# Scaling prologue: row sums moved to the Activation engine, and cross-partition maxima done through PE transposes instead of GpSimd all-reduces

A Trainium2 kernel in raw Bass, reviewed for correctness before it was run.

## The reference

~~~python
import numpy as np
import jax
import jax.numpy as jnp
def _softmax(x, axis=-1):
    return jax.nn.softmax(x, axis=axis)
def _gelu(x):
    return jax.nn.gelu(x, approximate=True)
def _silu(x):
    return jax.nn.silu(x)
def _sigmoid(x):
    return jax.nn.sigmoid(x)
def _layernorm(x, axis=-1, eps=1e-05):
    m = jnp.mean(x, axis=axis, keepdims=True)
    v = jnp.var(x, axis=axis, keepdims=True)
    return (x - m) / jnp.sqrt(v + eps)
def _scatter_add(tgt, idx, src, axis=0):
    return tgt.at[idx].add(src)
def _segment_sum(src, seg, n):
    return jax.ops.segment_sum(src, seg, n)
kernel_name = 'mk_seq_postln_d1_jaxref_r4_864b27'
def setup_inputs(seed: int=0):
    np.random.seed(seed)
    _w = jnp.asarray
    def _L0_attn_setup():
        import jax, jax.numpy as jnp
        import numpy as np
        B, L, DM = (4, 512, 256)
        key = jax.random.key(seed)
        ks = jax.random.split(key, 13)
        n = lambda k, shape, s=1.0: jax.random.normal(k, shape, dtype=jnp.float32) * s
        W_SCALE = 0.02
        K_SCALE = 0.02
        return {'u': n(ks[0], (B, L, DM)), 'Wq': n(ks[1], (DM, DM), W_SCALE), 'bq': n(ks[2], (DM,), W_SCALE), 'Wk': n(ks[3], (DM, DM), W_SCALE), 'bk': n(ks[4], (DM,), W_SCALE), 'Wv': n(ks[5], (DM, DM), W_SCALE), 'bv': n(ks[6], (DM,), W_SCALE), 'k_kernel': n(ks[7], (DM, L), K_SCALE), 'k_D': n(ks[8], (DM,)), 'ssm_kernel': n(ks[9], (DM, L), K_SCALE), 'D': n(ks[10], (DM,)), 'Wo': n(ks[11], (DM, DM), W_SCALE), 'bo': n(ks[12], (DM,), W_SCALE)}
    _L0_attn_in = _L0_attn_setup()
    def _L0_ffn_setup():
        import jax, jax.numpy as jnp
        import numpy as np
        import math
        BETA = 0.9
        THRESHOLD = 1.0
        NUM_STEPS = 5
        ALPHA = 2.0
        @jax.custom_vjp
        def spike_fn(u):
            return (u > 0).astype(u.dtype)
        def _spike_fwd(u):
            return (spike_fn(u), u)
        def _spike_bwd(u, g):
            s = jnp.pi / 2.0 * ALPHA * u
            return (g * (ALPHA / 2.0) / (1.0 + s * s),)
        spike_fn.defvjp(_spike_fwd, _spike_bwd)
        key = jax.random.key(seed)
        k1, k2, k3 = jax.random.split(key, 3)
        n_embd = 256
        x = jax.random.normal(k1, (4, 512, n_embd), dtype=jnp.float32)
        W_fc = jax.random.normal(k2, (4 * n_embd, n_embd), dtype=jnp.float32) / math.sqrt(n_embd)
        W_proj = jax.random.normal(k3, (n_embd, 4 * n_embd), dtype=jnp.float32) / math.sqrt(4 * n_embd)
        return {'x': x, 'W_fc': W_fc, 'W_proj': W_proj}
    _L0_ffn_in = _L0_ffn_setup()
    _d = {'L0_attn_u': _L0_attn_in['u'], 'L0_attn_Wq': _L0_attn_in['Wq'], 'L0_attn_bq': _L0_attn_in['bq'], 'L0_attn_Wk': _L0_attn_in['Wk'], 'L0_attn_bk': _L0_attn_in['bk'], 'L0_attn_Wv': _L0_attn_in['Wv'], 'L0_attn_bv': _L0_attn_in['bv'], 'L0_attn_k_kernel': _L0_attn_in['k_kernel'], 'L0_attn_k_D': _L0_attn_in['k_D'], 'L0_attn_ssm_kernel': _L0_attn_in['ssm_kernel'], 'L0_attn_D': _L0_attn_in['D'], 'L0_attn_Wo': _L0_attn_in['Wo'], 'L0_attn_bo': _L0_attn_in['bo'], 'L0_ffn_W_fc': _L0_ffn_in['W_fc'], 'L0_ffn_W_proj': _L0_ffn_in['W_proj']}
    _x0 = _d['L0_attn_u']
    _d['L0_attn_u'] = jax.random.normal(jax.random.fold_in(jax.random.key(seed), 1), (16, 512, 256), dtype=_x0.dtype)
    del _x0
    return _d
def reference(L0_attn_u, L0_attn_Wq, L0_attn_bq, L0_attn_Wk, L0_attn_bk, L0_attn_Wv, L0_attn_bv, L0_attn_k_kernel, L0_attn_k_D, L0_attn_ssm_kernel, L0_attn_D, L0_attn_Wo, L0_attn_bo, L0_ffn_W_fc, L0_ffn_W_proj):
    def _L0_attn_ref(u, Wq, bq, Wk, bk, Wv, bv, k_kernel, k_D, ssm_kernel, D, Wo, bo):
        import jax, jax.numpy as jnp
        import numpy as np
        B, L, DM = (4, 512, 256)
        Lseq = u.shape[1]
        fft_size = 2 * Lseq
        q = jnp.einsum('blh,dh->bdl', u, Wq) + bq[None, :, None]
        k = jnp.einsum('blh,dh->bdl', u, Wk) + bk[None, :, None]
        v = jnp.einsum('blh,dh->bdl', u, Wv) + bv[None, :, None]
        k_kernel_f = jnp.fft.rfft(k_kernel, n=fft_size)
        k_f = jnp.fft.rfft(k, n=fft_size)
        shift_k = jnp.fft.irfft(k_kernel_f[None] * k_f, n=fft_size)[..., :Lseq]
        k = shift_k + k_D[None, :, None] * k
        kv = k * v
        kv_f = jnp.fft.rfft(kv, n=fft_size)
        ssm_kernel_f = jnp.fft.rfft(ssm_kernel, n=fft_size)
        y = jnp.fft.irfft(kv_f * ssm_kernel_f[None], n=fft_size)[..., :Lseq]
        y = y + kv * D[None, :, None]
        y = y * q
        y = jnp.swapaxes(y, 1, 2)
        return jnp.einsum('blh,oh->blo', y, Wo) + bo
    def _L0_ffn_ref(x, W_fc, W_proj):
        import jax, jax.numpy as jnp
        import numpy as np
        import math
        BETA = 0.9
        THRESHOLD = 1.0
        NUM_STEPS = 5
        ALPHA = 2.0
        @jax.custom_vjp
        def spike_fn(u):
            return (u > 0).astype(u.dtype)
        def _spike_fwd(u):
            return (spike_fn(u), u)
        def _spike_bwd(u, g):
            s = jnp.pi / 2.0 * ALPHA * u
            return (g * (ALPHA / 2.0) / (1.0 + s * s),)
        spike_fn.defvjp(_spike_fwd, _spike_bwd)
        h = jnp.square(jax.nn.relu(jnp.einsum('bsd,fd->bsf', x, W_fc)))
        y = jnp.einsum('bsf,df->bsd', h, W_proj)
        def step(mem, _):
            reset = jax.lax.stop_gradient(spike_fn(mem - THRESHOLD))
            mem_new = BETA * mem + y - reset * THRESHOLD
            spk = spike_fn(mem_new - THRESHOLD)
            return (mem_new, spk)
        mem0 = jnp.zeros_like(y)
        _, spks = jax.lax.scan(step, mem0, None, length=NUM_STEPS)
        return jnp.sum(spks, axis=0) / NUM_STEPS
    x = L0_attn_u
    x = _layernorm(x + _L0_attn_ref(x, L0_attn_Wq, L0_attn_bq, L0_attn_Wk, L0_attn_bk, L0_attn_Wv, L0_attn_bv, L0_attn_k_kernel, L0_attn_k_D, L0_attn_ssm_kernel, L0_attn_D, L0_attn_Wo, L0_attn_bo), axis=-1)
    x = _layernorm(x + _L0_ffn_ref(x, L0_ffn_W_fc, L0_ffn_W_proj), axis=-1)
    return x
_drawn_inputs = setup_inputs
def setup_inputs(seed=0):
    import zlib
    import numpy as np
    out = dict(_drawn_inputs(seed))
    spreads = {}
    factors = {'L0_attn_bq': 8.0,
     'L0_attn_bk': 8.0,
     'L0_attn_bv': 8.0,
     'L0_attn_k_kernel': 5.25,
     'L0_attn_k_D': 2.704,
     'L0_attn_ssm_kernel': 5.227}
    for name, (base, spread) in spreads.items():
        noise = np.random.default_rng([zlib.crc32(name.encode()), seed]).standard_normal(out[name].shape)
        drawn = base * np.exp(spread * noise) if base else spread * noise
        out[name] = jnp.asarray(drawn.astype(out[name].dtype))
    for name, factor in factors.items():
        out[name] = (out[name] * factor).astype(out[name].dtype)
    return out
~~~

## The kernel before

This version passed the check below.

Parts that the change does not touch are left out, as marked.

~~~python
from contextlib import ExitStack
import concourse.bass as bass
from concourse import mybir
ALU = mybir.AluOpType
ACT = mybir.ActivationFunctionType
F32 = mybir.dt.float32
F16 = mybir.dt.float16
BF16 = mybir.dt.bfloat16
I32 = mybir.dt.int32
AX = mybir.AxisListType
P = 128
B, L, D, F = 16, 512, 256, 1024
NI = L // P
DT = D // P
FT = F // P
TOK = B * L
COL = NI * B
CH = 32
NC = D // CH
G = 8
GPC = CH // G
NG = D // G
HG = G // 2
HP = P // 2
QP = P // 4
ROWS = P + D * 2 * L
NCOPY = 16
SLICE = G * 2 * L
AHEAD = 8
NKP = 2 * AHEAD
NU = 8
UP = TOK // NU
BOTH = 4
PIECES = 2
EPS = 1e-5
X1S = 2.0 ** 10
cW, cK1, cK2, cF, cP, cH, cLK, cLV, cBK, cBV, cL1 = range(11)
NST = 11
def spike_thresholds():
# ... lines 40 to 60 left out
def build(nc, uT, u, wcat, wk_n, wv_n, bias, bo, k1, k2, kd1, kd2, woT, wfT, wpT, out):
    theta = spike_thresholds()
    STAIRS = 2 * len(theta)
    w16_dram = nc.dram_tensor("w16_dram", [P, NC, 2, DT * 3 * CH], F16, kind="Internal").ap()
    ksplit_dram = nc.dram_tensor("ksplit_dram", [2, D * 2 * L], F16, kind="Internal").ap()
    kpad_dram = nc.dram_tensor("kpad_dram", [2, NCOPY, ROWS], F16, kind="Internal").ap()
    with ExitStack() as ctx:
        def sb(name, shape, dt):
            return ctx.enter_context(nc.sbuf_tensor(name, shape, dt))
        def sem(name):
            return ctx.enter_context(nc.semaphore(name))
        qy = sb("qy", [P, D * COL], F32)
        ident = sb("ident", [P, P], F32)
        ident16 = sb("ident16", [P, P], BF16)
        part_max = sb("part_max", [P, 16], F32)
        all_max = sb("all_max", [P, 16], F32)
        u_maxima = sb("u_maxima", [P, NU + 2], F32)
        u_max = sb("u_max", [P, 1], F32)
        data_max = sb("data_max", [P, 4], F32)
        w_scale = sb("w_scale", [P, 6], F32)
        w_unscale = sb("w_unscale", [P, 6], F32)
        d_scale = sb("d_scale", [P, 3], F32)
        d_unscale = sb("d_unscale", [P, 3], F32)
        relu_scale = sb("relu_scale", [P, 1], F32)
        scratch = sb("scratch", [P, 16], F32)
        read_factor = sb("read_factor", [P, 8], F32)
        stair_at = sb("stair_at", [P, 8], F32)
        cell = sb("cell", [P, 2], F32)
        eps = sb("eps", [P, NI], F32)
        half_neg = sb("half_neg", [P, NI], F32)
        KB = 256
        arena = sb("arena", [P, 628 * KB // 4], F32)
        at = [0]
        def part(kb, dt, pattern=None, **dims):
            a = arena[:, int(at[0]):int(at[0] + kb * KB)]
            at[0] += kb * KB
            if dt != F32:
                a = a.bitcast(dt)
            return a.rearrange(pattern, **dims) if pattern else a
        u16 = part(64, F16, "p (a t n) -> p a t n", a=2, t=DT)
        kbuf = part(8, F32, "p (a b n) -> p a b n", a=GPC, b=GPC)
        vbuf = part(8, F32, "p (a b n) -> p a b n", a=GPC, b=GPC)
        kv = part(2, F32)
        wcur = part(0.75, F16, "p (a t n) -> p a t n", a=2, t=DT)
        wnext = part(0.75, F16, "p (a t n) -> p a t n", a=2, t=DT)
        kv16 = part(4, F16, "p (r a n) -> p r a n", r=2, a=2)
        k16 = part(2, F16, "p (a n) -> p a n", a=2)
        causal = part(0.25, F16)
        zeros = part(0.25, F16)
        bias_b = part(3, F32, "p (c s d) -> p c s d", c=NC, s=3)
        t_at = at[0]
        T = part(8 * 8, F16, "p (k c a n) -> p k c a n", k=8, c=HG, a=2)
        step_st = k16[:, 0, 0:P]
        at[0] = 0
        w16 = part(6, F16, "p (c a x) -> p c a x", c=NC, a=2)
        at[0] = t_at + 4 * 8 * KB
        k_st = part(8, F32, "p (c t n) -> p c t n", c=2, t=DT)
        ksplit = part(8, F16, "p (c t a n) -> p c t a n", c=2, t=DT, a=2)
        w_st = part(6, F32, "p (c x) -> p c x", c=NC)
        wn_st = part(4, F32, "p (c t n) -> p c t n", c=2, t=DT)
        kd_st = part(0.25, F32)[:, 0:2 * DT].rearrange("p (c t) -> p c t", c=2)
        at[0] = 0
        wf16 = part(8, F16, "p (a t n) -> p a t n", a=2, t=DT)
        wp16 = part(8, F16, "p (a t n) -> p a t n", a=2, t=FT)
        spread_max = part(0.5, F32)
        at[0] = 20 * KB
        stage_at = at[0]
        wf_st = part(8, F32, "p (t n) -> p t n", t=DT)
        wp_st = part(8, F32, "p (t n) -> p t n", t=FT)
        at[0] = stage_at
        h_square = part(8, F32, "p (r n) -> p r n", r=4)
        h16 = part(16, F16, "p (a f n) -> p a f n", a=2, f=FT)
        yT = part(4, F32, "p (t n) -> p t n", t=DT)
        wo = part(2, F32, "p (t n) -> p t n", t=DT)
        bo_b = part(1, F32)
        sum1 = part(4, F32, "p (i n) -> p i n", i=NI)
        u_bo = part(8, F32, "p (r i n) -> p r i n", r=2, i=NI)
        y_seq = part(8, F32, "p (r i n) -> p r i n", r=2, i=NI)
        x1 = part(8, F32, "p (r i n) -> p r i n", r=2, i=NI)
        x16 = part(8, F16, "p (r a t n) -> p r a t n", r=2, a=2, t=DT)
        relu_h = part(16, F32, "p (r n) -> p r n", r=FT)
        spike_count = part(2, BF16)
        x2 = part(4, F32, "p (i n) -> p i n", i=NI)
# ... lines 144 to 149 left out
        ps = ctx.enter_context(nc.psum_tensor("ps", [P, 8, 512], F32))
        PA = ps[:, 0:4, :]
        PAS = (PA, ps[:, 4:8, :])
        PC1 = ps[:, 4:6, :]
        PC2 = ps[:, 6:8, :]
        PT = ps[:, 0:2, :]
        PW = ps[:, 2:4, :]
        PN = PW.rearrange("p a (i n) -> p (a i) n", n=D)
        PH = ps[:, 4:6, :]
        PD = ps[:, 6:8, :]
        ld_k, ld_w, ld_b, ld_wf, ld_wp, ld_wo = (sem(n) for n in ("ld_k", "ld_w", "ld_b", "ld_wf", "ld_wp", "ld_wo"))
        ld_u = [sem(f"ld_u{n}") for n in range(NU)]
        id_zero, id_done, part_max_done, all_max_done = (
            sem(n) for n in ("id_zero", "id_done", "part_max_done", "all_max_done"))
        u_maxima_done, u_max_done, scales1, scale_u, scales2 = (
            sem(n) for n in ("u_maxima_done", "u_max_done", "scales1", "scale_u", "scales2"))
        part_max2_done, turned2, spread2, all_max2_done, scales3 = (
            sem(n) for n in ("part_max2_done", "turned2", "spread2", "all_max2_done", "scales3"))
        all_max2_read = sem("all_max2_read")
        vlink = sem("vlink")
        w_scaled, w_hi, w_lo, f_hi, f_lo = (sem(n) for n in ("w_scaled", "w_hi", "w_lo", "f_hi", "f_lo"))
        u_hi, u_lo, u_scaled, u_lo_pool = (sem(n) for n in ("u_hi", "u_lo", "u_scaled", "u_lo_pool"))
        kpad_zero, kpad_hi, kpad_lo, kpad_head, ksplit_out, w16_out = (
            sem(n) for n in ("kpad_zero", "kpad_hi", "kpad_lo", "kpad_head", "ksplit_out", "w16_out"))
        kpad_out = [sem(f"kpad_out{n}") for n in range(NKP)]
        t_in = [sem(f"t_in{n}") for n in range(4)]
        t2_in = [sem(f"t2_in{n}") for n in range(4)]
        t2_zero = sem("t2_zero")
        t_zero, c1_masked, c2_masked, c2_copied = (
            sem(n) for n in ("t_zero", "c1_masked", "c2_masked", "c2_copied"))
        c1_copied = [sem(f"c1_copied{n}") for n in range(2)]
        c1_half, c2_half, c2_widened, causal_done = (
            sem(n) for n in ("c1_half", "c2_half", "c2_widened", "causal_done"))
        ld_wcur, ld_wnext, wcur_ready = (sem(n) for n in ("ld_wcur", "ld_wnext", "wcur_ready"))
        proj, proj_read, keys_read, k_hi, k_lo = (sem(n) for n in ("proj", "proj_read", "keys_read", "k_hi", "k_lo"))
        kv_ready, kv_hi, kv_lo, y_ready = (sem(n) for n in ("kv_ready", "kv_hi", "kv_lo", "y_ready"))
# ... lines 186 to 201 left out
        GC = G * COL
        u_st = qy[:, :].rearrange("p (t n) -> p t n", t=DT)
        y_by_token = qy[:, :].rearrange("p (d i b) -> p i d b", d=D, i=NI)
        POOL_PIECES = (5, 7)
# ... lines 206 to 209 left out
        def group_in(buf, s):
            nth = s % GPC
            return buf[:, :, nth] if s % PAIR < GPC else buf[:, nth]
        def keys_of(s):
            return group_in(kbuf, s).rearrange("p q (m b) -> p q m b", b=4)
# ... lines 215 to 225 left out
        PAIR = 2 * GPC
# ... lines 227 to 234 left out
        def _(sp):
            for c, k in enumerate((k1, k2)):
                sp.dma_start(k_st[:, c], k.rearrange("(t p) n -> p t n", p=P)).then_inc(ld_k, 16)
            sp.dma_start(w_st, wcat).then_inc(ld_w, 16)
            for c, w in enumerate((wk_n, wv_n)):
                sp.dma_start(wn_st[:, c], w.rearrange("(t p) n -> p t n", p=P)).then_inc(ld_w, 16)
            for n in range(NU):
                sp.dma_start(u_st[:, :, n * UP:(n + 1) * UP],
                             uT.rearrange("(t p) n -> p t n", p=P)[:, :, n * UP:(n + 1) * UP]).then_inc(ld_u[n], 16)
            def spread(g):
                at, n = g * SLICE, SLICE // 16
                for conv in range(2):
                    src = ksplit_dram[conv, at:at + SLICE].rearrange("(r n) -> r n", n=n)
                    dst = kpad_dram[conv, :, P + at:P + at + SLICE].rearrange("k (r n) -> r k n", n=n)
                    sp.dma_start(dst, src.unsqueeze(1).to_broadcast([16, NCOPY, n])).then_inc(kpad_out[g % NKP], 16)
            def load_windows(conv, half, g):
                row = HG * 2 * L
# ... lines 252 to 260 left out
                else:
                    for n in range(PIECES):
                        sp.dma_start(windows1_of(g, half)[0:HP, n * c:(n + 1) * c].rearrange("p c a n -> p (c a n)"),
                                     bass.AP(first.tensor, first.offset + n * run,
                                             [[ROWS - HP // NCOPY, NCOPY], [-1, HP // NCOPY], [1, run]])
                                     ).then_inc(t_in[g % 2 * 2 + half], 16)
            def load_w(chunk, dst, done):
                sp.dma_start(dst.rearrange("p a t x -> p (a t x)"),
                             w16_dram[:, chunk:chunk + 1].rearrange("p c a x -> p (c a x)")).then_inc(done, 16)
            sp.wait_ge(w16_out, 16)
            load_w(0, wcur, ld_wcur)
# ... lines 272 to 289 left out
            def load_u(b, r):
                sp.dma_start(u_bo[:, r], u[bass.ds(b * NI, NI)].rearrange("i p n -> p i n")).then_inc(ld_u_seq[r], 16)
            for s in range(NG):
                chunk = s // GPC + 2
# ... lines 294 to 314 left out
            def store(b, r):
                sp.wait_ge(out_ready, b + 1)
                sp.dma_start(out[bass.ds(b * NI, NI)].rearrange("i p n -> p i n"), out_buf[:, r]).then_inc(stored[r], 16)
            def next_u(b, r):
                sp.wait_ge(sum1_ready, b - 1)
# ... lines 320 to 328 left out
            store(B - 3, 1)
            store(B - 2, 0)
            store(B - 1, 1)
            for r in range(2):
                sp.wait_ge(stored[r], 16 * (B // 2))
        @block.scalar
        def _(act):
            for c, d in enumerate((kd1, kd2)):
                act.dma_start(kd_st[:, c], d.rearrange("(t p) -> p t", p=P),
                              allow_slow_non_contiguous=True).then_inc(ld_k, 16)
            act.dma_start(bias_b.rearrange("p c s d -> p (c s d)"), bias.partition_broadcast(P)).then_inc(ld_b, 16)
            def as_pairs(dst, src):
                return dst.bitcast(F32), src.bitcast(F32)
            act.wait_ge(id_done, 2)
            nc.scalar.activation(*as_pairs(causal, step_st), ACT.Copy).then_inc(causal_done, 1)
            act.wait_ge(scales1, 1)
            nc.scalar.activation(w_st, w_st, ACT.Copy, scale=w_scale[:, cW:cW + 1]).then_inc(w_scaled, 1)
            act.wait_ge(w_scaled, 1)
            nc.scalar.activation(w16[:, :, 0], w_st, ACT.Copy).then_inc(w_hi, 1)
            for c in range(2):
                nc.scalar.activation(k_st[:, c], k_st[:, c], ACT.Copy,
                                     scale=w_scale[:, cK1 + c:cK1 + c + 1]).then_inc(w_scaled, 1)
            for c in range(2):
                act.wait_ge(w_scaled, c + 2)
                nc.scalar.activation(ksplit[:, c, :, 0], k_st[:, c], ACT.Copy).then_inc(kpad_hi, 1)
            act.wait_ge(w_lo, 1)
            act.wait_ge(w_hi, 1)
            act.dma_start(w16_dram, w16).then_inc(w16_out, 16)
            act.wait_ge(kpad_lo, 2)
            act.wait_ge(kpad_hi, 2)
            for c in range(2):
                act.dma_start(ksplit_dram[c].rearrange("(t p n) -> p t n", p=P, t=DT),
                              ksplit[:, c].rearrange("p t a n -> p t (a n)")).then_inc(ksplit_out, 16)
            act.wait_ge(scale_u, 1)
            act.wait_ge(w16_out, 16)
            for n in range(NU):
                piece, hi = u_st[:, :, n * UP:(n + 1) * UP], u16[:, 0, :, n * UP:(n + 1) * UP]
                if n in POOL_PIECES:
# ... lines 367 to 403 left out
            def norm(half, i, r):
                src, dst = (sum1, x1[:, r]) if half == 0 else (x2, out_buf[:, r])
                act.wait_ge((shift1_ready, shift2_ready)[half], i + 1)
                for j in range(NI):
                    last = nc.scalar.activation(dst[:, j], src[:, j], ACT.Identity, bias=neg_mean[:, half, j:j + 1],
                                                scale=inv_root[:, half, j:j + 1])
                last.then_inc((x1_ready, out_ready)[half], 1)
# ... lines 411 to 421 left out
            HI_LAG = 3
# ... lines 423 to 461 left out
            norm(1, B - 1, 1)
        @block.gpsimd
        def _(pool):
            nc.gpsimd.memset(ident[:, :], 0.0).then_inc(id_zero, 1)
            nc.gpsimd.memset(zeros, 0.0).then_inc(kpad_zero, 1)
            nc.gpsimd.memset(step_st, 1.0).then_inc(id_zero, 1)
            nc.gpsimd.memset(half_neg[:, :], -0.5).then_inc(id_zero, 1)
            nc.gpsimd.memset(eps[:, :], EPS).then_inc(id_zero, 1)
            pool.wait_ge(id_zero, 4)
            nc.gpsimd.affine_select(out=ident[:, :], in_=ident[:, :], compare_op=ALU.not_equal, fill=1.0,
                                    base=0, pattern=[[-1, P]], channel_multiplier=1).then_inc(id_done, 1)
            nc.gpsimd.affine_select(out=step_st, in_=step_st, compare_op=ALU.is_ge, fill=0.0,
                                    base=0, pattern=[[1, P]], channel_multiplier=-1).then_inc(id_done, 1)
            pool.wait_ge(id_done, 1)
            nc.gpsimd.tensor_copy(ident16[:, :], ident[:, :]).then_inc(id_done, 1)
            pool.wait_ge(part_max_done, 1)
            nc.gpsimd.partition_all_reduce(all_max[:, 0:NST], part_max[:, 0:NST], P, bass.bass_isa.ReduceOp.max
                                           ).then_inc(all_max_done, 1)
            pool.wait_ge(w_hi, 1)
            nc.gpsimd.tensor_tensor(w16[:, :, 1], w_st, w16[:, :, 0], ALU.subtract).then_inc(w_lo, 1)
            for c in range(2):
                pool.wait_ge(kpad_hi, c + 1)
                nc.gpsimd.tensor_tensor(ksplit[:, c, :, 1], k_st[:, c], ksplit[:, c, :, 0], ALU.subtract
                                        ).then_inc(kpad_lo, 1)
            pool.wait_ge(u_maxima_done, 1)
            nc.gpsimd.partition_all_reduce(u_max[:, :], u_maxima[:, NU:NU + 1], P, bass.bass_isa.ReduceOp.max
                                           ).then_inc(u_max_done, 1)
            def k_part(s, g):
                pool.wait_ge(k_hi, g + 1)
                nc.gpsimd.tensor_tensor(by_quarter(k16[:, 1]), keys_of(s), by_quarter(k16[:, 0]),
                                        ALU.subtract).then_inc(k_lo, 1)
            def step(s, base, more):
                if not (isinstance(base, int) and base + s == NG - 1):
                    k_part(s + 1, base + s + 1)
                pool.wait_ge(kv_hi, base + s + 1)
                nc.gpsimd.tensor_tensor(kv16[:, s % 2, 1], kv, kv16[:, s % 2, 0], ALU.subtract).then_inc(kv_lo, 1)
            def split_u(n):
                pool.wait_ge(u_hi, n + 1)
                cols = slice(n * UP, (n + 1) * UP)
                nc.gpsimd.tensor_tensor(u16[:, 1, :, cols], u_st[:, :, cols], u16[:, 0, :, cols], ALU.subtract
                                        ).then_inc(u_lo_pool, 1)
            for n in POOL_PIECES:
                split_u(n)
            k_part(0, 0)
            phase1(pool, step)
            def gather(i, r):
                if not isinstance(i, int) or i >= 2:
                    pool.wait_ge(y_turned, i - 1)
                nc.gpsimd.tensor_copy(y_seq[:, r], y_by_token[:, :, :, bass.ds(i, 1)].rearrange("p i d b -> p i (d b)")
                                      ).then_inc(y_seq_ready, 1)
            def add_bo(i, r, nth):
                pool.wait_ge(ld_u_seq[r], 16 * nth)
                nc.gpsimd.tensor_tensor(u_bo[:, r], u_bo[:, r],
                                        bo_b[:, 0:D].unsqueeze(1).to_broadcast([P, NI, D]), ALU.add
                                        ).then_inc(u_bo_ready, 1)
            def h_part(i, f):
                pool.wait_ge(h_hi, i * FT + f + 1)
                nc.gpsimd.tensor_tensor(h16[:, 1, f], h_square[:, f % 4], h16[:, 0, f], ALU.subtract).then_inc(h_lo, 1)
            def root(half, i):
                pool.wait_ge((moments1_ready, moments2_ready)[half], i + 1)
                nc.gpsimd.tensor_tensor(var_eps[:, half], mean_var[:, half, :, 1], eps[:, :], ALU.add
                                        ).then_inc(var_eps_ready[half], 1)
                pool.wait_ge(var_eps_ready[half], i + 1)
                nc.gpsimd.tensor_tensor(inv_root[:, half], var_eps[:, half], half_neg[:, :], ALU.pow
                                        ).then_inc((root1_ready, root2_ready)[half], 1)
            pool.wait_ge(ld_wo, 32)
            add_bo(0, 0, 1)
            add_bo(1, 1, 1)
            pool.wait_ge(y_ready, NG)
            gather(1, 1)
            gather(2, 0)
            root(0, 0)
            def body(i, r, nth, left, first=False):
                if left:
                    root(0, i + 1)
# ... lines 537 to 540 left out
                if left > 1:
                    add_bo(i + 2, r, nth)
                if left > 2:
                    gather(i + 3, 1 - r)
            body(0, 0, 2, 3, True)
            with pool.Fori(0, B // 2 - 2) as pair:
                body(pair * 2 + 1, 1, pair + 2, 3)
                body(pair * 2 + 2, 0, pair + 3, 3)
# ... lines 549 to 551 left out
            root(1, B - 1)
        @block.tensor
        def _(pe):
            def project(quarter, n, banks=PA, before=0):
                if not isinstance(n, int) or n > before:
                    pe.wait_ge(proj_read, n - before)
                for b in range(4 * quarter, 4 * quarter + 4):
                    for i in range(NI):
                        o = banks[:, i, b % 4 * P:b % 4 * P + 3 * CH]
                        tok = b * L + i * P
                        k = 0
                        for t in range(DT):
                            for x, w in ((0, 0), (0, 1), (1, 0)):
                                last = nc.tensor.matmul(o, u16[:, x, t, tok:tok + P],
                                                        wcur[:, w, t],
                                                        start=(k == 0), stop=(k == 3 * DT - 1))
                                k += 1
                last.then_inc(proj, 1)
            def convolve(half, out, data, taps, done):
                for c in range(HG):
                    ch = half * HG + c
                    k = 0
                    for delta in range(NI):
                        cols = (NI - delta) * B
                        for tp, xp in ((0, 0), (0, 1), (1, 0)):
                            last = nc.tensor.matmul(out[:, ch * COL + delta * B:(ch + 1) * COL],
                                                    taps(c, tp)[:, delta * P:(delta + 1) * P],
                                                    data[:, xp, ch * COL:ch * COL + cols],
                                                    start=(k == 0), stop=(k == 3 * NI - 1))
                            k += 1
                last.then_inc(done, 1)
            pe.wait_ge(ld_wcur, 16)
            for quarter in range(GPC):
                pieces = (quarter + 1) * NU // GPC
                by_pool = sum(n < pieces for n in POOL_PIECES)
                pe.wait_ge(u_lo, pieces - by_pool)
                if by_pool:
                    pe.wait_ge(u_lo_pool, by_pool)
                project(quarter, quarter, PAS[quarter % 2], 1)
            def conv1(s, g):
                pe.wait_ge(k_lo, g + 1)
                if not isinstance(g, int) or g >= 2:
                    pe.wait_ge(kv_ready, g - 1)
                for half in range(2):
                    pe.wait_ge(c1_copied[half], g + 1)
                    convolve(half, PC1[:, s % 2], k16, lambda c, a: windows1_of(s, half)[:, c, a], c1_half)
            def conv2(s, g):
# ... lines 599 to 605 left out
            def step(g):
# ... lines 607 to 613 left out
                if g:
                    conv2(g - 1, g - 1)
            def pair_of_steps(nth):
                g = FIRST + 2 * nth
                with pe.If(nth < (NG - GPC - FIRST) // 2):
                    with pe.If(nth % 2 == 0):
                        pe.wait_ge(wcur_ready, nth + FIRST // 2 + 2)
                        project(0, g + GPC)
                    with pe.Else():
                        project(2, g + GPC)
                conv1(0, g)
                conv2(1, g - 1)
                with pe.If(nth < (NG - GPC - FIRST) // 2):
                    with pe.If(nth % 2 == 0):
                        project(1, g + 1 + GPC)
                    with pe.Else():
# ... lines 630 to 632 left out
            FIRST = GPC
            for g in range(FIRST):
                step(g)
            with pe.Fori(0, (NG - FIRST) // 2) as nth:
                pair_of_steps(nth)
            conv2(NG - 1, NG - 1)
            pe.wait_ge(id_done, 3)
            pe.wait_ge(part_max2_done, 1)
            nc.tensor.transpose(ps[0:3, 0, 0:P], part_max[:, cF:cF + 3], ident[:, :]).then_inc(turned2, 1)
            pe.wait_ge(spread2, 1)
            nc.tensor.transpose(ps[:, 1, 0:3], spread_max[0:3, :], ident[0:3, 0:3]).then_inc(all_max2_done, 1)
            def turn(src, done):
                for i in range(NI):
                    for t in range(DT):
                        last = nc.tensor.transpose(PT[:, t, i * P:(i + 1) * P], src[:, i, t * P:(t + 1) * P],
                                                   ident[:, :])
                last.then_inc(done, 1)
            def turn_y(i, r):
                if isinstance(i, int) and i == 0:
# ... lines 652 to 713 left out
            def turn_counts(i, left):
# ... lines 715 to 717 left out
                for j in range(NI):
                    for t in range(DT):
                        last = nc.tensor.matmul(PN[:, j, t * P:(t + 1) * P], spike_count[:, t * L + j * P:t * L + (j + 1) * P],
                                                ident16[:, :], start=True, stop=True)
                last.then_inc(counts_turned, 1)
# ... lines 723 to 756 left out
        def _(dve):
            links = [0]
            def link(ins):
                links[0] += 1
                ins.then_inc(vlink, 1)
                dve.wait_ge(vlink, links[0])
            def pow2(dst, inv, src, tmp):
                link(nc.vector.tensor_scalar(tmp, src, 1e-12, None, ALU.max))
                link(nc.vector.tensor_scalar(tmp.bitcast(I32), tmp.bitcast(I32), 0x7F800000, None, ALU.bitwise_and))
                link(nc.vector.tensor_scalar(dst.bitcast(I32), tmp.bitcast(I32), -1.0, float(268 << 23),
                                             ALU.mult, ALU.add))
                link(nc.vector.tensor_scalar(inv.bitcast(I32), dst.bitcast(I32), -1.0, float(254 << 23),
                                             ALU.mult, ALU.add))
            nc.vector.memset(T[HP:P, 0:4].rearrange("p k c a n -> p (k c a) n")[:, :, 0:HP], 0.0).then_inc(t_zero, 1)
            link(nc.vector.memset(part_max[:, :], 0.0))
            dve.wait_ge(ld_k, 64)
            for c in range(2):
                tap0 = k_st[:, c, :, 0:1].rearrange("p t o -> p (t o)")
                link(nc.vector.tensor_tensor(tap0, tap0, kd_st[:, c], ALU.add))
            def max_abs(dst, src, axis=AX.XY):
                link(nc.vector.tensor_reduce(dst, src, axis, ALU.max, apply_absolute_value=True))
            def max_of_row_sums(col, src, n):
                link(nc.vector.tensor_reduce(scratch[:, 0:n], src, AX.X, ALU.add, apply_absolute_value=True))
                max_abs(part_max[:, col:col + 1], scratch[:, 0:n], AX.X)
            for c in range(2):
                max_abs(part_max[:, cK1 + c:cK1 + c + 1], k_st[:, c])
            max_of_row_sums(cL1, k_st[:, 0], DT)
            dve.wait_ge(ld_w, 48)
            max_abs(part_max[:, cW:cW + 1], w_st)
            max_of_row_sums(cLK, wn_st[:, 0], DT)
            max_of_row_sums(cLV, wn_st[:, 1], DT)
            dve.wait_ge(ld_b, 16)
            for col, s in ((cBK, 0), (cBV, 1)):
                max_abs(part_max[:, col:col + 1], bias_b[:, :, s])
            dve.wait_ge(vlink, links[0])
            nc.vector.tensor_copy(part_max[:, NST:NST + 1], part_max[:, 0:1]).then_inc(part_max_done, 1)
            dve.wait_ge(all_max_done, 1)
            pow2(w_scale[:, 0:3], w_unscale[:, 0:3], all_max[:, 0:3], scratch[:, 0:3])
            nc.vector.memset(part_max[:, cF:cF + 3], 0.0).then_inc(scales1, 1)
            for n in range(NU):
                dve.wait_ge(ld_u[n], 16)
                max_abs(u_maxima[:, n:n + 1], u_st[:, :, n * UP:(n + 1) * UP])
            nc.vector.tensor_reduce(u_maxima[:, NU:NU + 1], u_maxima[:, 0:NU], AX.X, ALU.max).then_inc(u_maxima_done, 1)
            dve.wait_ge(u_max_done, 1)
            pow2(d_scale[:, 0:1], d_unscale[:, 0:1], u_max[:, :], scratch[:, 0:1])
            nc.vector.memset(cell[:, 0:1], 0.0).then_inc(scale_u, 1)
            link(nc.vector.tensor_scalar(scratch[:, 0:1], u_max[:, :], all_max[:, cLV:cLV + 1], all_max[:, cBV:cBV + 1],
                                         ALU.mult, ALU.add))
            link(nc.vector.tensor_scalar(data_max[:, 1:2], u_max[:, :], all_max[:, cLK:cLK + 1], all_max[:, cBK:cBK + 1],
                                         ALU.mult, ALU.add))
            link(nc.vector.tensor_scalar(data_max[:, 2:3], data_max[:, 1:2], all_max[:, cL1:cL1 + 1], scratch[:, 0:1],
                                         ALU.mult, ALU.mult))
            pow2(d_scale[:, 1:3], d_unscale[:, 1:3], data_max[:, 1:3], scratch[:, 1:3])
            uw = read_factor[:, 1:2]
            link(nc.vector.tensor_tensor(uw, d_unscale[:, 0:1], w_unscale[:, cW:cW + 1], ALU.mult))
            nc.vector.tensor_tensor(read_factor[:, 0:1], uw, d_scale[:, 1:2], ALU.mult)
            link(nc.vector.tensor_scalar(scratch[:, 0:1], d_scale[:, 2:3], d_unscale[:, 1:2], w_unscale[:, cK1:cK1 + 1], ALU.mult, ALU.mult))
            link(nc.vector.tensor_tensor(read_factor[:, 2:3], scratch[:, 0:1], uw, ALU.mult))
            nc.vector.tensor_scalar(read_factor[:, 3:4], d_unscale[:, 2:3], w_unscale[:, cK2:cK2 + 1], uw, ALU.mult, ALU.mult)
            nc.vector.tensor_scalar(bias_b[:, :, 1], bias_b[:, :, 1], scratch[:, 0:1], None, ALU.mult)
            nc.vector.tensor_scalar(bias_b[:, :, 2], bias_b[:, :, 2], d_scale[:, 0:1], w_scale[:, cW:cW + 1],
                                    ALU.mult, ALU.mult)
# ... lines 819 to 828 left out
            def bias_of(chunk, s):
                b = bias_b[:, bass.ds(chunk, 1), s].rearrange("p c d -> p (c d)")
                return b.to_broadcast([P, CH, NI * 4])
            def read_scaled(s, buf, quarter, r, chunk, banks):
                src, factor, bias_s = tiles_of(banks, s), read_factor[:, 2 * s:2 * s + 1], bias_of(chunk, s)
                if r == 0:
                    return nc.vector.scalar_tensor_tensor(buf[:, quarter].rearrange("p b (d m) -> p (b d) m", d=G),
                                                          src, factor, bias_s, ALU.mult, ALU.add)
                for n in range(GPC):
                    some = slice(n * G, (n + 1) * G)
                    last = nc.vector.scalar_tensor_tensor(buf[:, n, quarter].rearrange("p (d m) -> p d m", d=G),
                                                          src[:, some], factor, bias_s[:, some], ALU.mult, ALU.add)
                return last
            def read_keys_queries(quarter, r, n, chunk, banks=PA):
                dve.wait_ge(proj, n + 1)
                read_scaled(0, kbuf, quarter, r, chunk, banks).then_inc(keys_read, 1)
                dst = quarter_of(qy[:, bass.ds(chunk * CH * COL, CH * COL)], quarter)
                nc.vector.tensor_tensor(dst.rearrange("p (d i) b -> p d i b", i=NI),
                                        tiles_of(banks, 2).rearrange("p d (i b) -> p d i b", b=4),
                                        bias_of(chunk, 2).rearrange("p d (i b) -> p d i b", b=4), ALU.add)
            def read_values(quarter, r, chunk, banks=PA):
                read_scaled(1, vbuf, quarter, r, chunk, banks).then_inc(proj_read, 1)
# ... lines 851 to 856 left out
            def mask(conv, s, g, half):
# ... lines 858 to 861 left out
                if conv:
                    tri, all_taps = windows2_of(g, half)[0:QP, :, :, 0:QP], causal[0:QP, 0:QP]
                    all_taps = all_taps.unsqueeze(1).unsqueeze(1).to_broadcast([QP, 2, HG, QP])
                else:
                    tri = windows1_of(s, half)[0:HP].rearrange("p c a n -> p (c a) n")[:, :, 0:HP]
# ... lines 867 to 899 left out
            windows1(1, 1)
            dve.wait_ge(u_lo, NU - len(POOL_PIECES))
            dve.wait_ge(u_lo_pool, len(POOL_PIECES))
            dve.wait_ge(w16_out, 16)
# ... lines 904 to 952 left out
            link(nc.vector.tensor_reduce(scratch[0:3, 8:9], ps[0:3, 0, 0:P], AX.X, ALU.max))
            nc.vector.tensor_copy(spread_max[0:3, :], scratch[0:3, 8:9].to_broadcast([3, P])).then_inc(spread2, 1)
            dve.wait_ge(all_max2_done, 1)
            nc.vector.tensor_copy(all_max[:, 3:6], ps[:, 1, 0:3]).then_inc(all_max2_read, 1)
            dve.wait_ge(all_max2_read, 1)
            pow2(w_scale[:, 3:6], w_unscale[:, 3:6], all_max[:, 3:6], scratch[:, 0:3])
# ... lines 959 to 968 left out
            nc.vector.scalar_tensor_tensor(wf16[:, 1], wf_st, w_scale[:, cF:cF + 1], wf16[:, 0],
                                           ALU.mult, ALU.subtract).then_inc(f_lo, 1)
            def norm_factors(half, i, src):
                dve.wait_ge((sum1_ready, sum2_ready)[half], i + 1)
                for j in range(NI):
# ... lines 974 to 984 left out
            def first_sum(i, r):
# ... lines 986 to 989 left out
                nc.vector.tensor_tensor(sum1.rearrange("p i n -> p (i n)"), PW.rearrange("p a n -> p (a n)"),
                                        u_bo[:, r].rearrange("p i n -> p (i n)"), ALU.add).then_inc(sum1_ready, 1)
                norm_factors(0, i, sum1)
            def split_x(i, r):
# ... lines 994 to 1001 left out
            def spikes(i, half, edges):
                dve.wait_ge(down_done, i * 2 + half + 1)
                y, c = PD[:, half], spike_count[:, half * 512:(half + 1) * 512]
                for n in edges:
                    if n == 0:
                        ins = nc.vector.tensor_scalar(c, y, stair_at[:, 0:1], None, ALU.is_gt)
                    else:
                        dve.wait_ge(stair, i * STAIRS + half * len(theta) + n)
                        ins = nc.vector.scalar_tensor_tensor(c, y, stair_at[:, n:n + 1], c, ALU.is_gt, ALU.add)
                    ins.then_inc(stair, 1)
            def second_sum(i, r, first):
                dve.wait_ge(counts_turned, i + 1)
# ... lines 1014 to 1029 left out
            last.then_inc(moments1_ready, 1)
            nc.vector.memset(cell[:, 0:1], 0.0).then_inc(sum1_ready, 1)
            norm_shift(0, 0)
            dve.wait_ge(f_hi, 2)
# ... lines 1034 to 1062 left out
def kernel(**inputs):
# ... lines 1064 to 1079 left out
    for name, a in arrays.items():
        ins[f"in_{name}"] = np.ascontiguousarray(a)
        args.append(nc.dram_tensor(f"in_{name}", a.shape, mybir.dt.from_np(a.dtype), kind="ExternalInput").ap())
    args.append(nc.dram_tensor("out", (B * NI, P, D), F32, kind="ExternalOutput").ap())
# ... lines 1084 to 1087 left out
~~~

## The change

The scale-finding prologue is shortened by taking two slow jobs off their engines. The absolute row sums of the first kernel's taps and of the two weight matrices are computed by ScalarE `ACT.Abs` activations with `accum_out`, so VectorE only takes maxima of the results. The two GpSimd `partition_all_reduce` calls become a transpose, a VectorE maximum, a broadcast into `spread_max` and a transpose back, the scheme the kernel already uses for its second set of maxima.

~~~diff
--- before.py
+++ after.py
@@ -75,8 +75,9 @@
         part_max = sb("part_max", [P, 16], F32)
         all_max = sb("all_max", [P, 16], F32)
         u_maxima = sb("u_maxima", [P, NU + 2], F32)
         u_max = sb("u_max", [P, 1], F32)
+        row_sums = sb("row_sums", [P, 6], F32)
         data_max = sb("data_max", [P, 4], F32)
         w_scale = sb("w_scale", [P, 6], F32)
         w_unscale = sb("w_unscale", [P, 6], F32)
         d_scale = sb("d_scale", [P, 3], F32)
@@ -124,8 +125,11 @@
         wp16 = part(8, F16, "p (a t n) -> p a t n", a=2, t=FT)
         spread_max = part(0.5, F32)
         at[0] = 20 * KB
         stage_at = at[0]
+        at[0] = 32 * KB
+        row_junk = part(2, F32)
+        at[0] = stage_at
         wf_st = part(8, F32, "p (t n) -> p t n", t=DT)
         wp_st = part(8, F32, "p (t n) -> p t n", t=FT)
         at[0] = stage_at
         h_square = part(8, F32, "p (r n) -> p r n", r=4)
@@ -166,8 +170,10 @@
         part_max2_done, turned2, spread2, all_max2_done, scales3 = (
             sem(n) for n in ("part_max2_done", "turned2", "spread2", "all_max2_done", "scales3"))
         all_max2_read = sem("all_max2_read")
         vlink = sem("vlink")
+        taps_ready, row_sums_done = (sem(n) for n in ("taps_ready", "row_sums_done"))
+        turned0, spread0, max_read = (sem(n) for n in ("turned0", "spread0", "max_read"))
         w_scaled, w_hi, w_lo, f_hi, f_lo = (sem(n) for n in ("w_scaled", "w_hi", "w_lo", "f_hi", "f_lo"))
         u_hi, u_lo, u_scaled, u_lo_pool = (sem(n) for n in ("u_hi", "u_lo", "u_scaled", "u_lo_pool"))
         kpad_zero, kpad_hi, kpad_lo, kpad_head, ksplit_out, w16_out = (
             sem(n) for n in ("kpad_zero", "kpad_hi", "kpad_lo", "kpad_head", "ksplit_out", "w16_out"))
@@ -340,8 +346,16 @@
             def as_pairs(dst, src):
                 return dst.bitcast(F32), src.bitcast(F32)
             act.wait_ge(id_done, 2)
             nc.scalar.activation(*as_pairs(causal, step_st), ACT.Copy).then_inc(causal_done, 1)
+            def add_rows(src, size, n):
+                nc.scalar.activation(row_junk[:, 0:size], src, ACT.Abs, accum_out=row_sums[:, n:n + 1]).then_inc(row_sums_done, 1)
+            act.wait_ge(ld_w, 48)
+            for n in range(2 * DT):
+                add_rows(wn_st[:, n // DT, n % DT], D, DT + n)
+            act.wait_ge(taps_ready, 1)
+            for n in range(DT):
+                add_rows(k_st[:, 0, n], L, n)
             act.wait_ge(scales1, 1)
             nc.scalar.activation(w_st, w_st, ACT.Copy, scale=w_scale[:, cW:cW + 1]).then_inc(w_scaled, 1)
             act.wait_ge(w_scaled, 1)
             nc.scalar.activation(w16[:, :, 0], w_st, ACT.Copy).then_inc(w_hi, 1)
@@ -473,20 +487,14 @@
             nc.gpsimd.affine_select(out=step_st, in_=step_st, compare_op=ALU.is_ge, fill=0.0,
                                     base=0, pattern=[[1, P]], channel_multiplier=-1).then_inc(id_done, 1)
             pool.wait_ge(id_done, 1)
             nc.gpsimd.tensor_copy(ident16[:, :], ident[:, :]).then_inc(id_done, 1)
-            pool.wait_ge(part_max_done, 1)
-            nc.gpsimd.partition_all_reduce(all_max[:, 0:NST], part_max[:, 0:NST], P, bass.bass_isa.ReduceOp.max
-                                           ).then_inc(all_max_done, 1)
             pool.wait_ge(w_hi, 1)
             nc.gpsimd.tensor_tensor(w16[:, :, 1], w_st, w16[:, :, 0], ALU.subtract).then_inc(w_lo, 1)
             for c in range(2):
                 pool.wait_ge(kpad_hi, c + 1)
                 nc.gpsimd.tensor_tensor(ksplit[:, c, :, 1], k_st[:, c], ksplit[:, c, :, 0], ALU.subtract
                                         ).then_inc(kpad_lo, 1)
-            pool.wait_ge(u_maxima_done, 1)
-            nc.gpsimd.partition_all_reduce(u_max[:, :], u_maxima[:, NU:NU + 1], P, bass.bass_isa.ReduceOp.max
-                                           ).then_inc(u_max_done, 1)
             def k_part(s, g):
                 pool.wait_ge(k_hi, g + 1)
                 nc.gpsimd.tensor_tensor(by_quarter(k16[:, 1]), keys_of(s), by_quarter(k16[:, 0]),
                                         ALU.subtract).then_inc(k_lo, 1)
@@ -579,8 +587,18 @@
                                                     data[:, xp, ch * COL:ch * COL + cols],
                                                     start=(k == 0), stop=(k == 3 * NI - 1))
                             k += 1
                 last.then_inc(done, 1)
+            def cross_max(src, n, nth, ready, done):
+                pe.wait_ge(ready, 1)
+                nc.tensor.transpose(ps[0:n, 6, 0:P], src, ident[:, :]).then_inc(turned0, 1)
+                pe.wait_ge(spread0, nth + 1)
+                nc.tensor.transpose(ps[:, 7, 0:n], spread_max[0:n, :], ident[0:n, 0:n]).then_inc(done, 1)
+            pe.wait_ge(id_done, 3)
+            cross_max(part_max[:, 0:NST], NST, 0, part_max_done, all_max_done)
+            pe.wait_ge(max_read, 1)
+            cross_max(u_maxima[:, NU:NU + 1], 1, 1, u_maxima_done, u_max_done)
+            pe.wait_ge(max_read, 2)
             pe.wait_ge(ld_wcur, 16)
             for quarter in range(GPC):
                 pieces = (quarter + 1) * NU // GPC
                 by_pool = sum(n < pieces for n in POOL_PIECES)
@@ -771,34 +789,43 @@
             link(nc.vector.memset(part_max[:, :], 0.0))
             dve.wait_ge(ld_k, 64)
             for c in range(2):
                 tap0 = k_st[:, c, :, 0:1].rearrange("p t o -> p (t o)")
-                link(nc.vector.tensor_tensor(tap0, tap0, kd_st[:, c], ALU.add))
+                ins = nc.vector.tensor_tensor(tap0, tap0, kd_st[:, c], ALU.add)
+                link(ins)
             def max_abs(dst, src, axis=AX.XY):
                 link(nc.vector.tensor_reduce(dst, src, axis, ALU.max, apply_absolute_value=True))
             def max_of_row_sums(col, src, n):
                 link(nc.vector.tensor_reduce(scratch[:, 0:n], src, AX.X, ALU.add, apply_absolute_value=True))
                 max_abs(part_max[:, col:col + 1], scratch[:, 0:n], AX.X)
+            nc.vector.memset(cell[:, 0:1], 0.0).then_inc(taps_ready, 1)
             for c in range(2):
                 max_abs(part_max[:, cK1 + c:cK1 + c + 1], k_st[:, c])
-            max_of_row_sums(cL1, k_st[:, 0], DT)
             dve.wait_ge(ld_w, 48)
             max_abs(part_max[:, cW:cW + 1], w_st)
-            max_of_row_sums(cLK, wn_st[:, 0], DT)
-            max_of_row_sums(cLV, wn_st[:, 1], DT)
+            dve.wait_ge(row_sums_done, 3 * DT)
+            for n, col in enumerate((cL1, cLK, cLV)):
+                max_abs(part_max[:, col:col + 1], row_sums[:, n * DT:(n + 1) * DT], AX.X)
             dve.wait_ge(ld_b, 16)
             for col, s in ((cBK, 0), (cBV, 1)):
                 max_abs(part_max[:, col:col + 1], bias_b[:, :, s])
             dve.wait_ge(vlink, links[0])
             nc.vector.tensor_copy(part_max[:, NST:NST + 1], part_max[:, 0:1]).then_inc(part_max_done, 1)
-            dve.wait_ge(all_max_done, 1)
+            def cross_max(n, nth, dst, done):
+                dve.wait_ge(turned0, nth + 1)
+                link(nc.vector.tensor_reduce(scratch[0:n, 8:9], ps[0:n, 6, 0:P], AX.X, ALU.max))
+                nc.vector.tensor_copy(spread_max[0:n, :], scratch[0:n, 8:9].to_broadcast([n, P])).then_inc(spread0, 1)
+                dve.wait_ge(done, 1)
+                nc.vector.tensor_copy(dst, ps[:, 7, 0:n]).then_inc(max_read, 1)
+                dve.wait_ge(max_read, nth + 1)
+            cross_max(NST, 0, all_max[:, 0:NST], all_max_done)
             pow2(w_scale[:, 0:3], w_unscale[:, 0:3], all_max[:, 0:3], scratch[:, 0:3])
             nc.vector.memset(part_max[:, cF:cF + 3], 0.0).then_inc(scales1, 1)
             for n in range(NU):
                 dve.wait_ge(ld_u[n], 16)
                 max_abs(u_maxima[:, n:n + 1], u_st[:, :, n * UP:(n + 1) * UP])
             nc.vector.tensor_reduce(u_maxima[:, NU:NU + 1], u_maxima[:, 0:NU], AX.X, ALU.max).then_inc(u_maxima_done, 1)
-            dve.wait_ge(u_max_done, 1)
+            cross_max(1, 1, u_max[:, :], u_max_done)
             pow2(d_scale[:, 0:1], d_unscale[:, 0:1], u_max[:, :], scratch[:, 0:1])
             nc.vector.memset(cell[:, 0:1], 0.0).then_inc(scale_u, 1)
             link(nc.vector.tensor_scalar(scratch[:, 0:1], u_max[:, :], all_max[:, cLV:cLV + 1], all_max[:, cBV:cBV + 1],
                                          ALU.mult, ALU.add))
~~~

## The check

The check is the build for the chip, then a run in the instruction-level simulator with its race detector on. The run must end, and the outputs must be finite and agree with the reference within bounds. The ways it can end:

A. it passes
B. a data race: two accesses to the same memory (SBUF, PSUM or DRAM) that nothing orders, a PSUM bank conflict among them
C. a semaphore race: a wait that different increments can meet, or an increment or clear that is not ordered with a wait and can change what the wait sees
D. deadlock or hang: instructions wait on each other for ever, whether the build finds the cycle, the simulator stops, or the run times out
E. NaN or inf turns up in an output or on the way
F. wrong values: finite, but they differ from the reference by more than the check allows
G. a read of memory that was never written or still holds another tile's data, or an access out of bounds
H. the build refuses the kernel: no space, an operand or instruction that the hardware rules do not allow, or a check of the builder such as low-precision accumulation
I. the chip stops the program with an error

## The review, before the run

**Arena overlap (highest risk).** `part` counts in KiB.
- `u16` covers 0–64, with its low half from 32, and `w16` covers 0–6. `spread_max` sits at 16–16.5 and `row_junk` at 32–34.
- `row_junk` holds 512 floats, enough for `size` = L = 512. `at[0] = stage_at` restores 20, so `wf_st` and everything after it keep their places.
- `spread_max` lies under the high half of `u16`. ScalarE writes that half only after `act.wait_ge(scale_u, 1)`. VectorE raises `scale_u` after the second `cross_max`, when PE has finished reading `spread_max`.
- `row_junk` lies under piece 0 of the low half. That piece is VectorE's, and VectorE has passed `dve.wait_ge(row_sums_done, 3 * DT)`. GpSimd's pieces 5 and 7 start at 42 and 46 KiB (t=0) and 58 and 62 KiB (t=1).
- `wn_st` and `k_st` lie under `T[:, 4:8]`. ScalarE's reads of them precede `row_sums_done`, then `scales1`, then `w16_out`, which SP waits for.

**`row_junk` rewritten six times (least trusted).** `add_rows` issues six activations with no wait on ScalarE's own results between them. All write `row_junk[:, 0:size]`, and nothing reads it. This is write-after-write on one in-order engine: the Trainium skill's "PSUM — Partial Sum Buffer" page calls the ScalarE queue strict FIFO. The hazard the skill measures on one engine is read-after-write ("VectorE: DVE Perf Modes"). Only a detector that demands a semaphore between two writes of one engine would object.

**Row sums.** The weight calls fill columns 2–5 and the tap calls fill 0–1. VectorE reads `row_sums[:, n * DT:(n + 1) * DT]` for `cL1, cLK, cLV`, that is 0:2, 2:4 and 4:6, which matches. Six increments meet a wait of 6. Each `accum_out` column is written before it is read, provided the accumulator starts fresh in each activation.

**Inputs of the row sums.** `ld_w` totals 16 + 32 = 48, and ScalarE waits for 48. The tap sums wait for `taps_ready`. VectorE raises it after both linked tap additions, which follow `ld_k` at its full 64. The in-place scaling of `k_st` and `w_st` still follows `scales1`.

**Handshake counts.**
- `turned0`: PE raises it twice; VectorE waits for 1 and 2.
- `spread0`: VectorE raises it twice; PE waits for 1 and 2.
- `max_read`: VectorE raises it twice; both engines wait for 1 and 2.
- `all_max_done` and `u_max_done`: one increment each. Each of these semaphores has a single producer.

**Deadlock.** ScalarE needs `id_done` 2, loads and `taps_ready`, and VectorE raises `taps_ready` before waiting for the row sums. PE needs `id_done` 3, which GpSimd raises without waiting on another engine. The `u` loads precede SP's wait for `w16_out`. PE reaches `ld_wcur` after both exchanges, and neither exchange needs `wcur`. No cycle.

**PSUM.** Bank 6 receives `ps[0:n, 6, 0:P]`, and VectorE's linked reduction precedes `spread0`. Bank 7 is read before `max_read`. The second exchange starts after `max_read` 1. Projection into banks 4–7 starts after `max_read` 2. Both regions are fully written before they are read.

**Reuse of small tiles.** The second writes of `spread_max` and `scratch[0:n, 8:9]` follow `all_max_done`, which closes the chain through PE. The two `cell` memsets are separated by `taps_ready`, ScalarE and `row_sums_done`. VectorE waits on `max_read` before reading `all_max` or `u_max`.

**Shapes.** The transposes have the form of the existing three-column pair, with n = 11 and n = 1. `ident[0:1, 0:1]` and `[1, P]` are legal slices. `part_max` is zeroed in full, so columns 3–5 transpose as zeros.

**Numerics.** The sums only feed bounds reduced to powers of two, so a different summation order is harmless. Transposing with an identity keeps finite maxima.

**Space.** `row_sums` adds 24 bytes per partition. `qy` is 64 KiB and the arena 157 KiB, so at most 3 KiB of 224 is left for the small tiles. The visible ones take about 1.2 KiB, so it should fit. Five semaphores are added.

**GpSimd.** Its later work is ordered by `w_hi`, `kpad_hi` and `u_hi`, which already imply the waits that were removed.

Chances: A 0.81, B 0.08, C 0.01, D 0.02, E 0.015, F 0.02, G 0.015, H 0.025, I 0.005.
Forecast: A.

## The result

The version failed with a data race.

~~~text
RaceCondition: Single-core race (core 0)
WRITE(arena) without proper synchronization with prior op WRITE(arena) which is Activation instruction #5, but this WRITE is only synchronized with Activation instructions through #0.
Prior Instruction I-569 : ACT Activation wait:S[ld_w]>=48 out=[dt.float32@arena_set+8192:[[40192, 128], [1, 256]], dt.float32@row_sums_set+2:[[6, 128], [1, 1]]] in=[dt.float32@arena_set+37632:[[40192, 128], [1, 256]], 0, 1, 0] func=ActivationFunctionType.Abs  update:S[row_sums_done]++1
Current Instruction I-570 : ACT Activation out=[dt.float32@arena_set+8192:[[40192, 128], [1, 256]], dt.float32@row_sums_set+3:[[6, 128], [1, 1]]] in=[dt.float32@arena_set+37888:[[40192, 128], [1, 256]], 0, 1, 0] func=ActivationFunctionType.Abs  update:S[row_sums_done]++1
Prior Instruction Traceback:
  File 
~~~

## The repair

A later version passed the same check. Against the failing version:

~~~diff
--- before.py
+++ after.py
@@ -121,19 +121,19 @@
         wn_st = part(4, F32, "p (c t n) -> p c t n", c=2, t=DT)
         kd_st = part(0.25, F32)[:, 0:2 * DT].rearrange("p (c t) -> p c t", c=2)
         at[0] = 0
         wf16 = part(8, F16, "p (a t n) -> p a t n", a=2, t=DT)
         wp16 = part(8, F16, "p (a t n) -> p a t n", a=2, t=FT)
         spread_max = part(0.5, F32)
         at[0] = 20 * KB
         stage_at = at[0]
         at[0] = 32 * KB
-        row_junk = part(2, F32)
+        row_junk = part(12, F32, "p (n k) -> p n k", n=6)
         at[0] = stage_at
         wf_st = part(8, F32, "p (t n) -> p t n", t=DT)
         wp_st = part(8, F32, "p (t n) -> p t n", t=FT)
         at[0] = stage_at
         h_square = part(8, F32, "p (r n) -> p r n", r=4)
         h16 = part(16, F16, "p (a f n) -> p a f n", a=2, f=FT)
         yT = part(4, F32, "p (t n) -> p t n", t=DT)
         wo = part(2, F32, "p (t n) -> p t n", t=DT)
         bo_b = part(1, F32)
@@ -342,19 +342,19 @@
             for c, d in enumerate((kd1, kd2)):
                 act.dma_start(kd_st[:, c], d.rearrange("(t p) -> p t", p=P),
                               allow_slow_non_contiguous=True).then_inc(ld_k, 16)
             act.dma_start(bias_b.rearrange("p c s d -> p (c s d)"), bias.partition_broadcast(P)).then_inc(ld_b, 16)
             def as_pairs(dst, src):
                 return dst.bitcast(F32), src.bitcast(F32)
             act.wait_ge(id_done, 2)
             nc.scalar.activation(*as_pairs(causal, step_st), ACT.Copy).then_inc(causal_done, 1)
             def add_rows(src, size, n):
-                nc.scalar.activation(row_junk[:, 0:size], src, ACT.Abs, accum_out=row_sums[:, n:n + 1]).then_inc(row_sums_done, 1)
+                nc.scalar.activation(row_junk[:, n, 0:size], src, ACT.Abs, accum_out=row_sums[:, n:n + 1]).then_inc(row_sums_done, 1)
             act.wait_ge(ld_w, 48)
             for n in range(2 * DT):
                 add_rows(wn_st[:, n // DT, n % DT], D, DT + n)
             act.wait_ge(taps_ready, 1)
             for n in range(DT):
                 add_rows(k_st[:, 0, n], L, n)
             act.wait_ge(scales1, 1)
             nc.scalar.activation(w_st, w_st, ACT.Copy, scale=w_scale[:, cW:cW + 1]).then_inc(w_scaled, 1)
             act.wait_ge(w_scaled, 1)
~~~

## Which parts matter

Each of these was run through the same check:

- only the part of the repair at lines 130 to 130 (from `row_junk = part(2, F32)`) of the failing version: was refused by the build ("IndexError: slice (Some(0), Some(256), None) for dimension 1 is out of range [0, 6] for [128, 6, 512] /   line 1111, in kernel: build(nc, *args) /   line 340, in build: @block.scalar")
- only the part of the repair at lines 351 to 351 (from `nc.scalar.activation(row_junk[:, 0:size], src, ACT.Abs, accum_out=row_`) of the failing version: was refused by the build ("IndexError: too many indices for AP: access pattern is 2-dimensional, but 3 were indexed /   line 1111, in kernel: build(nc, *args) /   line 340, in build: @block.scalar")

## Why

**The fault.** `add_rows` gives every call the same throwaway output. The line is `nc.scalar.activation(row_junk[:, 0:size], src, ACT.Abs, accum_out=row_sums[:, n:n + 1]).then_inc(row_sums_done, 1)`. It runs four times in the weight loop and twice in the tap loop, and ScalarE waits on none of its own results in between.

**The message, traced.**
- `row_junk` starts at 32 KiB, which is 32 × 256 = 8192 floats. Both instructions in the message write `arena_set+8192`, 256 floats long.
- `wn_st` starts at 147 KiB, which is 37632 floats. The prior instruction reads `+37632` and writes `row_sums_set+2`. That is the first weight call, n = 0, with column `DT + n` = 2.
- The current instruction reads `+37888`, which is 37632 + 256, and writes `row_sums_set+3`. That is the second call, n = 1.
- The prior one carries `wait:S[ld_w]>=48`. The current one shows no wait at all.

The first call raises `row_sums_done`, but ScalarE never waits on it. Its only waiter in the changed code is VectorE's `dve.wait_ge(row_sums_done, 3 * DT)`. The detector therefore knows ScalarE's work to be finished only "through #0", while the earlier write of these bytes is "#5". It reports a write after a write. Program order on ScalarE did not count for it as order between these two writes.

The `accum_out` writes go to separate columns and are not the subject of the report.

**More pairs behind it.** The calls that follow share the same bytes. The only other wait among the six is `act.wait_ge(taps_ready, 1)`, and VectorE raises `taps_ready` before it waits on `row_sums_done`. So the tap calls are not ordered after the weight calls either. The printed report shows only the first pair, so this is read from the code.

**The repair.** Two lines change. `row_junk = part(12, F32, "p (n k) -> p n k", n=6)` makes six rows of 512 floats. `row_junk[:, n, 0:size]` gives each call its own row: 2 to 5 for the weights, 0 and 1 for the taps. No two calls then write the same bytes. This removes the conflict itself; it does not hide an unordered pair.

The buffer now spans 32–44 KiB, still inside the low half of `u16`, which is written later. The passing run shows that the larger overlap is ordered.

**The partial runs.** Each line alone is refused by the build. With only the larger buffer, `row_junk[:, 0:size]` slices 256 out of a dimension of 6. With only the new index, a two-dimensional pattern is indexed three ways. The two lines are one change, and these runs do not weigh one against the other.

**What has nothing to do with it.** The PE exchange `cross_max`, `turned0`, `spread0`, `max_read`, PSUM banks 6 and 7, `taps_ready` and the removal of the two all-reduces stay as they were, and the later version passes.

Another cure would keep one buffer and make ScalarE wait on `row_sums_done` before each further call (not run). It would hold each call until the one before had completed.

## On a chip

Nothing shown suggests harm on a chip: no line reads `row_junk`, so the order in which its bytes land changes no result, and `dve.wait_ge(row_sums_done, 3 * DT)` holds back the visible later users until all six calls have completed. This rests on the code and on the statement in the Trainium skill's "PSUM — Partial Sum Buffer" page that ScalarE's queue is strict FIFO; no run on a chip is shown.

## The review in hindsight

The review found the exact place and named it least trusted, then forecast A with only 0.08 on B. The step that went wrong is "This is write-after-write on one in-order engine", closed with "Only a detector that demands a semaphore between two writes of one engine would object." It was assumed that this detector accepts FIFO order. The skill passages cited describe the hardware's queue and a read-after-write hazard; neither states the detector's rule. The check asks whether anything orders two accesses to the same memory.

The code hinted at the stricter rule. `link(nc.vector.memset(part_max[:, :], 0.0))` makes VectorE wait for its own memset, and the next VectorE instructions that touch `part_max` only write into it. The review also held the two `cell` memsets to that rule, since it looked for a chain through `taps_ready`, ScalarE and `row_sums_done` between two writes that no shown line reads. Asking the same of `row_junk` would have found no wait between the first and second `add_rows` calls.

Nothing in the runs contradicts its other findings: the counts and banks it cleared are unchanged in the version that passed, as are the arena overlaps except that of `row_junk`, which grew from 2 to 12 KiB there.

## What to carry to other kernels

In hand-synchronised code, count the unwanted main output of an accumulating instruction as a real write. When several such calls share one throwaway buffer, look for a semaphore wait that orders them: here the race detector reported two ScalarE calls without one, though one engine issued both and no line reads the bytes. Giving each call its own slice passed here. An argument from the hardware's in-order queue does not settle what the checker accepts.
